# Attention passes, a local-window attention stack and a gated mixing pass

A Trainium2 kernel in raw Bass, and a series of changes to it. Each change is traced through the code, then its result is given.

The kernel runs layer norm and attention passes, a six-layer `local_stack` of windowed attention with a gated feed-forward, and a final gated mix. In `local_stack` every engine runs the same `layers` schedule: one `body` per batch and layer and a closing one, with four chunks of four heads, partly in `Fori` loops. The chunks are pipelined, so `live(c, lag, b, prev)` says whether a stage working `lag` chunks behind has work. The tensor engine writes four PSUM tensors `R[0]` to `R[3]`, the scalar and vector engines read them, Pool does SBUF arithmetic, and sync moves weights and bands. Within its block only semaphores order the engines; a `Tally` counts the waits taken through `next` and `settle` subtracts them afterwards.

## The inputs

The reference program's inputs, by name, type and shape:

~~~text
L0_attn_x: float32 [8, 512, 128]
L0_attn_Wq: float32 [128, 128]
L0_attn_bq: float32 [128]
L0_attn_Wk: float32 [128, 128]
L0_attn_bk: float32 [128]
L0_attn_Wv: float32 [128, 128]
L0_attn_bv: float32 [128]
L0_attn_Wo: float32 [128, 128]
L0_attn_bo: float32 [128]
L0_ffn_Wqkv: float32 [6, 128, 3072]
L0_ffn_q_scale: float32 [6, 64]
L0_ffn_k_scale: float32 [6, 64]
L0_ffn_Wo: float32 [6, 1024, 128]
L0_ffn_ln_g: float32 [6, 128]
L0_ffn_ln_b: float32 [6, 128]
L0_ffn_W1: float32 [6, 128, 682]
L0_ffn_b1: float32 [6, 682]
L0_ffn_W2: float32 [6, 341, 128]
L0_ffn_b2: float32 [6, 128]
L1_attn_Wq: float32 [128, 128]
L1_attn_bq: float32 [128]
L1_attn_Wk: float32 [128, 128]
L1_attn_bk: float32 [128]
L1_attn_Wv: float32 [128, 128]
L1_attn_bv: float32 [128]
L1_attn_Wp: float32 [128, 128]
L1_attn_bp: float32 [128]
L1_ffn_W_r: float32 [128, 128]
L1_ffn_W_k: float32 [128, 128]
L1_ffn_W_v: float32 [128, 128]
L1_ffn_mu_r: float32 [128]
L1_ffn_mu_k: float32 [128]
~~~

## The kernel

This version passes the check below. Parts that the changes do not touch are left out, as marked.

~~~python
import math
from contextlib import ExitStack, contextmanager
import numpy as np
import concourse.bass as bass
from concourse import mybir
F32 = mybir.dt.float32
BF16 = mybir.dt.bfloat16
I32 = mybir.dt.int32
ALU = mybir.AluOpType
ACT = mybir.ActivationFunctionType
AX = mybir.AxisListType
D = 128
NB = 8
T = 512
NT = T // 128
LN_EPS = 1e-5
H = 16
HD = D // H
SPLIT = 3
KROWS = SPLIT * SPLIT * HD
ROWS = KROWS + SPLIT
VW = 32
DEPTH = 6
DH = 64
HALF = DH // 2
INNER = H * DH
WIN = 32
NC = 4
CH = H // NC
KC = T + WIN
DI = int(D * 4 * 2 / 3)
FCH = [128, 128, DI - 256]
MASKED = -1e37
QK_SCALE = 8.0
NVEC = 13
RSQRT_MAGIC = float(0x5F3759DF)
# ... lines 37 to 39 left out
    def next(self, sem, n=1):
        count = self.used.get(sem.name, (sem, 0))[1] + n
        self.used[sem.name] = (sem, count)
        return count
    def settle(self, eng):
        for sem, count in self.used.values():
            if count:
                eng.sem_inc(sem, -count)
        self.used = {}
@contextmanager
def semaphore_set(nc, prefix):
    with ExitStack() as ctx:
        taken = []
        def sem(name):
            taken.append(ctx.enter_context(nc.semaphore(f"{prefix}_{name}")))
# ... lines 55 to 58 left out
            def _(sp):
                for s in taken:
                    sp.sem_clear(s)
# ... lines 62 to 75 left out
def layernorm_pass(nc, name, C, src, dst_parts):
    with ExitStack() as ctx:
        def sb(n, shape, dt=F32):
            return ctx.enter_context(nc.sbuf_tensor(f"{name}_{n}", shape, dt))
# ... lines 80 to 85 left out
        mean_ps = [ctx.enter_context(nc.psum_tensor(f"{name}_mean{i}", [D, T], F32)) for i in range(2)]
        var_ps = ctx.enter_context(nc.psum_tensor(f"{name}_varp", [D, NB * NT], F32))
        bc_ps = [ctx.enter_context(nc.psum_tensor(f"{name}_bc{i}", [D, T], F32)) for i in range(2)]
# ... lines 89 to 92 left out
        def _(pe):
            def mean(b):
                if b >= 2:
                    pe.wait_ge(centred, b - 1)
                nc.tensor.matmul(mean_ps[b % 2][:], C["inv"][:], src[:, b, :], start=True, stop=True).then_inc(mean_ready, 1)
            mean(0)
            for b in range(NB):
                if b + 1 < NB:
                    mean(b + 1)
                pe.wait_ge(squared, b + 1)
                for t in range(NT):
                    last = nc.tensor.matmul(var_ps[:, b * NT + t:b * NT + t + 1], sq[:, b % 2, 128 * t:128 * t + 128],
                                            C["inv"][:, 0:1], start=True, stop=True)
                last.then_inc(var_ready, 1)
            pe.wait_ge(rstd_ready, 1)
            for b in range(NB):
                if b >= 2:
                    pe.wait_ge(bc_used, b - 1)
                for t in range(NT):
                    last = nc.tensor.transpose(bc_ps[b % 2][:, 128 * t:128 * t + 128],
                                               rstd[:, b * NT + t:b * NT + t + 1].to_broadcast([128, 128]), C["ident"][:])
                last.then_inc(bc_ready, 1)
        @block.scalar
        def _(act):
            for b in range(NB):
                act.wait_ge(centred, b + 1)
                if b >= 2:
                    act.wait_ge(var_ready, b - 1)
                nc.scalar.activation(sq[:, b % 2, :], xc[:, b, :], ACT.Square).then_inc(squared, 1)
        @block.vector
        def _(v):
            tally = Tally()
            for b in range(NB):
                v.wait_ge(mean_ready, b + 1)
                nc.vector.tensor_tensor(xc[:, b, :], src[:, b, :], mean_ps[b % 2][:], ALU.subtract).then_inc(centred, 1)
            v.wait_ge(var_ready, NB)
            nc.vector.tensor_scalar(var[:], var_ps[:], LN_EPS, None, ALU.add).then_inc(step, 1)
            v.wait_ge(step, tally.next(step))
            rsqrt(nc, v, tally, step, var[:], tmp[:], rstd[:]).then_inc(rstd_ready, 1)
            for b in range(NB):
                v.wait_ge(bc_ready, b + 1)
                for part, dst in dst_parts(b):
                    last = nc.vector.tensor_tensor(dst, xc[part, b, :], bc_ps[b % 2][part, :], ALU.mult)
                last.then_inc(bc_used, 1)
def attention_pass(nc, name, C, x, xn, w, rope):
    wq_d, bqkv_d, wk_d, wv_d, bv_d, wo_d, bo_d = w
    with ExitStack() as ctx:
        def sb(n, shape, dt=F32):
            return ctx.enter_context(nc.sbuf_tensor(f"{name}_{n}", shape, dt))
# ... lines 142 to 165 left out
        scratch = [nc.dram_tensor(f"{name}_scr{i}", [2, SPLIT, D, T], BF16).ap() for i in range(2)]
        rscratch = [nc.dram_tensor(f"{name}_rscr{i}", [SPLIT, H // 2, T], BF16).ap() for i in range(2)]
        pair = [ctx.enter_context(nc.psum_tensor(f"{name}_pair{i}", [D, 2, T], F32)) for i in range(2)]
        st = [ctx.enter_context(nc.psum_tensor(f"{name}_st{i}", [D, T], F32)) for i in range(2)]
        op = [ctx.enter_context(nc.psum_tensor(f"{name}_o{i}", [D, T], F32)) for i in range(2)]
# ... lines 171 to 205 left out
        SC = HD ** -0.5
# ... lines 207 to 266 left out
        def _(pool):
            for i in range(2):
                nc.gpsimd.memset(ks[1 - i][64:ROWS], 1.0).then_inc(pool_step, 1)
            pool.wait_ge(pool_step, 2)
            pool.sem_inc(pool_step, -2)
            pool.sem_inc(ones_ready, 2)
            if rope is not None:
                pool.wait_ge(loaded_pool, 16)
            def unit(par, s, m, e, f):
                seen = Tally()
                def split_rows(wait):
                    pool.wait_ge(rows_ready, seen.next(rows_ready))
                    if wait:
                        pool.wait_ge(rparts_free, seen.next(rparts_free))
                    for i in range(SPLIT):
                        last = nc.gpsimd.tensor_copy(rparts[:, i, :], rows[:] if i == 0 else rleft[:])
                        if i < SPLIT - 1:
                            last.then_inc(pool_step, 1)
                            pool.wait_ge(pool_step, seen.next(pool_step))
                            nc.gpsimd.tensor_tensor(rleft[:], rows[:] if i == 0 else rleft[:], rparts[:, i, :],
                                                    ALU.subtract).then_inc(pool_step, 1)
                            pool.wait_ge(pool_step, seen.next(pool_step))
                    last.then_inc(rows_split, 1)
                    pool.drain().then_inc(rows_used, 1)
                if e is not None:
                    split_rows(True)
                if rope is not None and s is not None:
                    pool.wait_ge(qk_ready, seen.next(qk_ready))
                    pool.wait_ge(sin_ready, seen.next(sin_ready))
                    for a in range(2):
                        nc.gpsimd.tensor_tensor(qk[:, a, :], qk[:, a, :], cos[:], ALU.mult).then_inc(pool_step, 1)
                    for a in range(2):
                        pool.wait_ge(pool_step, seen.next(pool_step))
                        last = nc.gpsimd.tensor_tensor(qk[:, a, :], qk[:, a, :], rs[:, a, :], ALU.add)
                    last.then_inc(rotated, 1)
                if m is not None:
                    split_rows(e is not None)
                seen.settle(pool)
            program(pool, unit)
        @block.scalar
        def _(act):
            act.wait_ge(loaded_act, 16)
            def unit(par, s, m, e, f):
                seen = Tally()
                before = 0 if f is None else 2
                def exponentials(n, r):
                    act.wait_ge(st_ready, seen.next(st_ready))
                    if r == 0 and n - 1 + before > 0:
                        act.wait_ge(pv_done, n - 1 + before)
                    nc.scalar.activation(pt[n % 2][:, r, :], st[r % 2][:], ACT.Exp, scale=SC).then_inc(exp_done, 1)
                def output_copy(count, g):
                    act.wait_ge(pv_done, count)
# ... lines 319 to 355 left out
        def _(v):
# ... lines 357 to 362 left out
            v.sem_inc(dve_step, -4)
            v.wait_ge(loaded_dve, 32 if rope is None else 48)
            def unit(par, s, m, e, f):
                seen = Tally()
                def normalise(g):
# ... lines 368 to 371 left out
                    nc.vector.tensor_tensor(ot[:, :, 4 * HD * g:4 * HD * (g + 1)].rearrange("p t (r e) -> p t r e", r=4),
                                            o[:, :, :, 0:HD], rsum[:].unsqueeze(3).to_broadcast([D, NT, 4, HD]),
                                            ALU.mult).then_inc(pair_dve[1], 1)
                def split(k):
                    i = k // 2
                    src = qk if i == 0 else left
                    if k > 0:
                        v.wait_ge(split_step, seen.next(split_step))
                    if k % 2 == 0:
                        last = nc.vector.tensor_copy(parts[:, i], src[:])
                    else:
                        last = nc.vector.tensor_tensor(left[:], src[:], parts[:, i], ALU.subtract)
                    last.then_inc(qk_split if k == 2 * SPLIT - 2 else split_step, 1)
                def maxima(n, i):
                    v.wait_ge(s_ready, seen.next(s_ready))
# ... lines 387 to 389 left out
                for n in range(H):
# ... lines 391 to 396 left out
                    if m is not None and n == 2:
                        v.wait_ge(v_ready, seen.next(v_ready))
                        nc.vector.tensor_tensor(vt[par][:, :, :, 0:HD], pair[1][:, 0, :].rearrange("p (k h e) -> p k h e", k=NT, e=HD),
                                                bv[:].rearrange("p (h e) -> p h e", e=HD).unsqueeze(1).to_broadcast([D, NT, H, HD]),
                                                ALU.add).then_inc(pair_dve[1], 1)
                    if f is not None and n == 3:
                        v.wait_ge(wo_ready, seen.next(wo_ready))
                        nc.vector.scalar_tensor_tensor(out=x[:, f, :], in0=pair[1][:, 0, :], scalar=bo[:, 0:1], in1=x[:, f, :],
                                                       op0=ALU.add, op1=ALU.add).then_inc(pair_dve[1], 1)
                    if e is not None and n in (5, 9, 13):
                        normalise(n // 4 - 1)
# ... lines 408 to 425 left out
        def _(pe):
            pe.wait_ge(loaded_pe, 64 if rope is None else 80)
            due = {0: None, 1: None}
            def unit(par, s, m, e, f):
# ... lines 430 to 435 left out
                def claim(i, released_by):
                    read(i)
                    due[i] = released_by
# ... lines 439 to 544 left out
def local_stack(nc, C, xs, A):
    with ExitStack() as ctx:
        def sb(n, shape, dt=F32):
            return ctx.enter_context(nc.sbuf_tensor(f"l_{n}", shape, dt))
# ... lines 549 to 557 left out
        block4 = sb("block4", [D, CH])
        xc = sb("xc", [D, T])
        t = sb("t", [D, 4, T])
        u = [sb(f"u{i}", [D, 4, T]) for i in range(2)]
        sq = [sb(f"sq{a}", [D, 2, T]) for a in range(2)]
        sqs = [sb(f"sqs{a}", [D, T]) for a in range(2)]
        qn, kn = sb("qn", [D, 2, T]), sb("kn", [D, 2, T])
        kbd = [sb(f"kbd{i}", [D, CH, KC]) for i in range(2)]
        norm = sb("norm", [D, NT * 2 * CH + NT])
        rn = sb("rn", [D, NT * 2 * CH + NT])
        minus_half = sb("minus_half", [D, NT * 2 * CH + NT])
        NSS = NT * 2 * CH
        rnx = sb("rnx", [D, NSS, HALF])
        p = sb("p", [D, NT * CH, 2 * WIN])
        pt = [sb(f"pt{i}", [D, 2, NT * CH, WIN]) for i in range(2)]
        smax = sb("smax", [D, NT * CH])
        ssum = sb("ssum", [D, NT * CH])
        srec = sb("srec", [D, NT * CH])
        pbd = [sb(f"pbd{i}", [D, NT + 1, NT * CH * WIN]) for i in range(2)]
        va = [sb(f"va{c}", [D, NT, CH * DH]) for c in range(NC)]
        ot = sb("ot", [D, INNER // D, T])
        xcn, fsq = sb("xcn", [D, T]), sb("fsq", [D, T])
        xng, xnf = fsq, xc
        hid = [fsq, xcn, sb("hid2", [D, T])]
        R = [ctx.enter_context(nc.psum_tensor(f"l_r{i}", [D, 2, T], F32)) for i in range(4)]
        names = ("late_pe late_act late_dve late_free wqkv_free qkvec_free consts_pe consts_dve xc_ready q_dve q_act k_dve k_act v_act sq_free "
                 "r2_act r0_dve r1_dve r3_dve rq_ready ra_ready sq_sum ss_ready norm_read norm_ready rn_ready rnx_ready b_ready r0_dve_b "
                 "qn_ready kn_ready kbd_full s_ready t_ready p_ready rec_ready pn_ready pt_ready pt_free pbd_free "
                 "va_ready pv_ready ot_ready wo_ready x_ready mean_ready centred fsq_ready bc_ready xng_ready "
                 "xnf_ready g_ready a_ready gelu_ready h_ready f_ready ffn_done step pstep init mask_full").split()
        S = {n: sem(n) for n in names}
        wqkv_full, qkvec_full, pbd_full = ([sem(f"{n}{i}") for i in range(2)] for n in ("wqkv_full", "qkvec_full", "pbd_full"))
        block = ctx.enter_context(nc.Block())
        def layers(eng, body):
            def layer(par, l, last=False):
                body(par, l, "last layer" if last else "layer", 0, NB - 1)
                with eng.Fori(1, NB) as b:
                    body(par, l, None, b, b - 1)
            body(0, 0, "layer", 0, None)
            with eng.Fori(1, NB) as b:
                body(0, 0, None, b, b - 1)
            with eng.Fori(0, DEPTH // 2 - 1) as i:
                layer(1, 2 * i + 1)
                layer(0, 2 * i + 2)
            layer(1, DEPTH - 1, last=True)
            body(1, None, None, None, NB - 1)
        def live(c, lag, b, prev):
            return b is not None if c >= lag else prev is not None
        @block.sync
        def _(sp):
            sp.dma_start(p[:].rearrange("p a b -> p (a b)"), A["mask"]).then_inc(S["mask_full"], 16)
            sp.dma_start(block4[:], A["block4"]).then_inc(S["consts_pe"], 16)
            sp.dma_start(tab[:], A["tab"]).then_inc(S["consts_dve"], 16)
            def load_early(p, l):
                sp.dma_start(wqkv[p][:], A["wqkv"][l]).then_inc(wqkv_full[p], 16)
                sp.dma_start(qkvec[p][:], A["vec"][l][:, 0:4]).then_inc(qkvec_full[p], 16)
            def load_late(l):
                sp.dma_start(wo[:], A["wo"][l]).then_inc(S["late_pe"], 16)
                sp.dma_start(w1[:], A["w1"][l]).then_inc(S["late_pe"], 16)
                sp.dma_start(w2[:], A["w2"][l]).then_inc(S["late_pe"], 16)
                sp.dma_start(vec[:], A["vec"][l]).then_inc(S["late_dve"], 16)
                sp.dma_start(vec_act[:], A["vec"][l]).then_inc(S["late_act"], 16)
            load_early(0, 0)
            load_late(0)
            def body(par, l, start, b, prev):
                seen = Tally()
                if start == "layer":
                    if prev is not None:
                        sp.wait_ge(S["wqkv_free"], seen.next(S["wqkv_free"]))
                        sp.wait_ge(S["qkvec_free"], seen.next(S["qkvec_free"]))
                    load_early(1 - par, l + 1)
                for c in range(NC):
                    if live(c, 3, b, prev):
                        sp.wait_ge(S["pbd_free"], seen.next(S["pbd_free"]))
                        sp.sem_inc(S["pt_free"], 1)
                        sp.wait_ge(S["pt_ready"], seen.next(S["pt_ready"]))
                        band, turned = pbd[c % 2], pt[c % 2]
                        for w in range(4):
                            q = slice(32 * w, 32 * w + 32)
                            sp.dma_start(band[q, w, :], turned[q, 1].rearrange("p u i -> p (u i)")).then_inc(pbd_full[c % 2], 16)
                        for w in range(1, 4):
                            q, above = slice(32 * w, 32 * w + 32), slice(32 * w - 32, 32 * w)
                            sp.dma_start(band[above, w, :], turned[q, 0].rearrange("p u i -> p (u i)")).then_inc(pbd_full[c % 2], 16)
                        sp.dma_start(band[96:128, NT, 0:(NT - 1) * CH * WIN],
                                     turned[0:32, 0, CH:, :].rearrange("p u i -> p (u i)")).then_inc(pbd_full[c % 2], 16)
                    if live(c, 1, b, prev):
                        sp.wait_ge(S["kn_ready"], seen.next(S["kn_ready"]))
                        for i in range(2):
                            for r in range(CH):
                                q = slice(32 * r, 32 * r + 32)
                                sp.dma_start(kbd[i][q, r, WIN:KC], kn[q, i, :]).then_inc(S["kbd_full"], 16)
                if start and prev is not None:
                    sp.wait_ge(S["late_free"], seen.next(S["late_free"]))
                    load_late(l)
                seen.settle(sp)
            layers(sp, body)
        @block.gpsimd
        def _(pool):
            nc.gpsimd.memset(minus_half[:], -0.5).then_inc(S["pstep"], 1)
            pool.wait_ge(S["pstep"], 1)
            def body(par, l, start, b, prev):
                seen = Tally()
                def inverse_roots(has_ss, has_var):
                    lo, hi = (0 if has_ss else NSS), (NSS + NT if has_var else NSS)
                    pool.wait_ge(S["norm_ready"], seen.next(S["norm_ready"]))
                    nc.gpsimd.tensor_tensor(rn[:, lo:hi], norm[:, lo:hi], minus_half[:, lo:hi], ALU.pow).then_inc(S["rn_ready"], 1)
                for c in range(NC):
                    buf = c % 2
                    has_ss, has_var = live(c, 1, b, prev), c == 3 and prev is not None
                    if b is None and (has_ss or has_var):
                        inverse_roots(has_ss, has_var)
                    if b is not None:
                        for a in range(2):
                            if a == 1 and (has_ss or has_var):
                                inverse_roots(has_ss, has_var)
                            pool.wait_ge(S["rq_ready"], seen.next(S["rq_ready"]))
                            nc.gpsimd.tensor_tensor(u[buf][:, 2 * a, :], t[:, 0, :], t[:, 3, :], ALU.subtract)
                            nc.gpsimd.tensor_tensor(u[buf][:, 2 * a + 1, :], t[:, 2, :], t[:, 1, :], ALU.add).then_inc(S["ra_ready"], 1)
                        nc.gpsimd.tensor_tensor(sqs[0][:], sq[0][:, 0, :], sq[0][:, 1, :], ALU.add)
                        nc.gpsimd.tensor_tensor(sqs[1][:], sq[1][:, 0, :], sq[1][:, 1, :], ALU.add).then_inc(S["sq_sum"], 1)
                        pool.drain().then_inc(S["sq_free"], 1)
                    if c == NC - 1:
                        seen.settle(pool)
                    if live(c, 2, b, prev):
                        pool.wait_ge(S["rec_ready"], seen.next(S["rec_ready"]))
                        nc.gpsimd.tensor_tensor(p[:], p[:], srec[:].unsqueeze(2).to_broadcast([D, NT * CH, 2 * WIN]),
                                                ALU.mult).then_inc(S["pn_ready"], 1)
                seen.settle(pool)
            layers(pool, body)
        @block.scalar
        def _(act):
            act.sem_inc(S["sq_free"], 1)
            def body(par, l, start, b, prev):
                seen = Tally()
                if start and prev is not None:
                    act.sem_inc(S["late_act"], -16)
                if b is not None:
                    nc.scalar.activation(xc[:], xs[:, b, 0:T], ACT.Copy).then_inc(S["xc_ready"], 1)
                for c in range(NC):
                    if b is not None:
                        act.wait_ge(S["sq_free"], seen.next(S["sq_free"]))
                        act.wait_ge(S["q_act"], seen.next(S["q_act"]))
                        nc.scalar.activation(sq[0][:], R[0][:], ACT.Square).then_inc(S["q_dve"], 1)
                        act.wait_ge(S["k_act"], seen.next(S["k_act"]))
                        nc.scalar.activation(sq[1][:], R[1][:], ACT.Square).then_inc(S["k_dve"], 1)
                    if c == 3 and prev is not None:
                        act.wait_ge(S["centred"], seen.next(S["centred"]))
                        nc.scalar.activation(fsq[:], xcn[:], ACT.Square).then_inc(S["fsq_ready"], 1)
                    if b is not None:
                        act.wait_ge(S["v_act"], seen.next(S["v_act"]))
                        nc.scalar.activation(va[c][:], R[2][:].rearrange("p a (k f) -> p (a k) f", k=2), ACT.Copy).then_inc(S["va_ready"], 1)
                        act.drain().then_inc(S["r2_act"], 1)
                    if live(c, 1, b, prev) or (c == 3 and prev is not None):
                        act.wait_ge(S["rn_ready"], seen.next(S["rn_ready"]))
                        if live(c, 1, b, prev):
                            nc.scalar.activation(rnx[:], rn[:, 0:NSS].unsqueeze(2).to_broadcast([D, NSS, HALF]), ACT.Copy)\
                                .then_inc(S["rnx_ready"], 1)
                        else:
                            act.sem_inc(S["rnx_ready"], 1)
                    if c == 3 and b is not None and not start:
                        act.wait_ge(S["late_act"], 16)
                    if live(c, 2, b, prev):
                        act.wait_ge(S["t_ready"], seen.next(S["t_ready"]))
                        nc.scalar.activation(p[:], p[:], ACT.Exp, scale=QK_SCALE).then_inc(S["p_ready"], 1)
                    if c == 3 and prev is not None:
                        act.wait_ge(S["xng_ready"], seen.next(S["xng_ready"]))
                        nc.scalar.activation(xnf[:], xng[:], ACT.Identity, bias=vec_act[:, 9:10]).then_inc(S["xnf_ready"], 1)
                    if live(c, 3, b, prev):
                        act.wait_ge(S["pv_ready"], seen.next(S["pv_ready"]))
                        cc = (c - 3) % NC
                        nc.scalar.activation(ot[:, 2 * cc:2 * cc + 2, :], R[1][:], ACT.Copy).then_inc(S["ot_ready"], 1)
                    if c == 3 and prev is not None:
                        seen.settle(act)
                        for i, n in enumerate(FCH):
                            act.wait_ge(S["g_ready"], seen.next(S["g_ready"]))
                            nc.scalar.activation(hid[i][0:n, :], R[(2, 3, 0)[i]][0:n, 0, :], ACT.Gelu,
                                                 bias=vec_act[0:n, 10 + i:11 + i]).then_inc(S["gelu_ready"], 1)
                seen.settle(act)
            layers(act, body)
        @block.vector
        def _(v):
            v.wait_ge(S["mask_full"], 16)
            nc.vector.tensor_copy(mask[:], p[:].rearrange("p a b -> p (a b)").rearrange("p (a b) -> p a b", a=2))
            nc.vector.tensor_copy(ident16[:], C["ident"][:])
            for i in range(2):
                nc.vector.memset(kbd[i][:], 0.0)
            for i in range(2):
# ... lines 745 to 748 left out
            def body(par, l, start, b, prev):
# ... lines 750 to 755 left out
                def halves_of_pool():
                    if unread["ra"]:
                        v.wait_ge(S["ra_ready"], seen.next(S["ra_ready"]))
                        unread["ra"] = 0
                def rotate(a):
                    halves_of_pool()
                    for half in range(2):
                        last = nc.vector.scalar_tensor_tensor(out=t[:, 2 * half:2 * half + 2, :],
                                                              in0=R[a][:, half, :].unsqueeze(1).to_broadcast([D, 2, T]),
                                                              scalar=qkvec[par][:, 2 * a + half:2 * a + half + 1],
                                                              in1=tab[:, 2 * a:2 * a + 2, :], op0=ALU.mult, op1=ALU.mult)
                    last.then_inc(S["rq_ready"], 1)
                    unread["ra"] = 1
                    nc.vector.engine_nop().then_inc(S["r0_dve"] if a == 0 else S["r1_dve"], 1)
                def transpose_p(c):
                    if live(c, 3, b, prev):
# ... lines 772 to 775 left out
                for c in range(NC):
# ... lines 777 to 779 left out
                    if c == 3 and prev is not None:
                        v.wait_ge(S["wo_ready"], seen.next(S["wo_ready"]))
                        nc.vector.tensor_tensor(xs[0:64, prev, 0:T], xs[0:64, prev, 0:T], R[2][0:64, 0, :], ALU.add).then_inc(S["step"], 1)
                        nc.vector.tensor_tensor(xs[64:128, prev, 1:T + 1], xs[64:128, prev, 1:T + 1], R[2][64:128, 0, :],
                                                ALU.add).then_inc(S["x_ready"], 1)
                        v.wait_ge(S["step"], seen.next(S["step"]))
                        v.wait_ge(S["mean_ready"], seen.next(S["mean_ready"]))
                        nc.vector.tensor_tensor(xcn[:], xs[:, prev, 0:T], R[2][:, 1, :], ALU.subtract).then_inc(S["centred"], 1)
                    if b is not None:
                        v.wait_ge(S["q_dve"], seen.next(S["q_dve"]))
                        rotate(0)
                    has_ss, has_var = live(c, 1, b, prev), c == 3 and prev is not None
                    if has_ss or has_var:
                        v.wait_ge(S["ss_ready"], seen.next(S["ss_ready"]))
                        if has_ss:
                            last = nc.vector.tensor_scalar(norm[:, 0:NSS], R[3][:, 0, 0:NSS], 1e-24, None, ALU.max)
                        if has_var:
                            last = nc.vector.tensor_scalar(norm[:, NSS:], R[3][:, 1, 0:NT], LN_EPS, None, ALU.add)
                        last.then_inc(S["norm_ready"], 1)
                        nc.vector.engine_nop().then_inc(S["norm_read"], 1)
                    transpose_p(c)
                    if b is not None:
                        v.wait_ge(S["k_dve"], seen.next(S["k_dve"]))
                        rotate(1)
                    if live(c, 2, b, prev):
                        v.wait_ge(S["s_ready"], seen.next(S["s_ready"]))
                        sc = R[3][:].rearrange("p a b -> p (a b)").rearrange("p (u k) -> p u k", k=2 * WIN)
                        nc.vector.tensor_reduce(out=smax[:], in_=sc, op=ALU.max, axis=AX.X).then_inc(S["step"], 1)
                        v.wait_ge(S["step"], seen.next(S["step"]))
                        nc.vector.tensor_tensor(p[:], sc, smax[:].unsqueeze(2).to_broadcast([D, NT * CH, 2 * WIN]),
                                                ALU.subtract).then_inc(S["t_ready"], 1)
                        nc.vector.engine_nop().then_inc(S["r3_dve"], 1)
                    if has_var:
                        v.wait_ge(S["bc_ready"], seen.next(S["bc_ready"]))
                        nc.vector.scalar_tensor_tensor(out=xng[:], in0=xcn[:], scalar=vec[:, 4:5], in1=R[2][:, 0, :],
                                                       op0=ALU.mult, op1=ALU.mult).then_inc(S["xng_ready"], 1)
                    if has_ss:
                        v.wait_ge(S["b_ready"], seen.next(S["b_ready"]))
                        halves_of_pool()
                        for a, (dst, ready) in enumerate(((qn, "qn_ready"), (kn, "kn_ready"))):
                            nc.vector.tensor_tensor(dst[:], u[par1][:, 2 * a:2 * a + 2, :],
                                                    R[0][:, a, :].unsqueeze(1).to_broadcast([D, 2, T]), ALU.mult).then_inc(S[ready], 1)
                        nc.vector.engine_nop().then_inc(S["r0_dve_b"], 1)
                    if live(c, 2, b, prev):
                        v.wait_ge(S["p_ready"], seen.next(S["p_ready"]))
                        nc.vector.tensor_reduce(out=ssum[:], in_=p[:], op=ALU.add, axis=AX.X).then_inc(S["step"], 1)
                        v.wait_ge(S["step"], seen.next(S["step"]))
                        nc.vector.reciprocal(srec[:], ssum[:]).then_inc(S["rec_ready"], 1)
                    if c == 3:
                        if prev is not None:
                            for i, n in enumerate(FCH):
                                v.wait_ge(S["a_ready"], seen.next(S["a_ready"]))
                                v.wait_ge(S["gelu_ready"], seen.next(S["gelu_ready"]))
                                nc.vector.scalar_tensor_tensor(out=hid[i][0:n, :], in0=R[(2, 3, 0)[i]][0:n, 1, :],
                                                               scalar=vec[0:n, 5 + i:6 + i], in1=hid[i][0:n, :],
                                                               op0=ALU.add, op1=ALU.mult).then_inc(S["h_ready"], 1)
                            seen.settle(v)
                            v.wait_ge(S["f_ready"], seen.next(S["f_ready"]))
                            nc.vector.scalar_tensor_tensor(out=xs[0:64, prev, 0:T], in0=R[2][0:64, 0, :], scalar=vec[0:64, 8:9],
                                                           in1=xs[0:64, prev, 0:T], op0=ALU.add, op1=ALU.add)
                            nc.vector.scalar_tensor_tensor(out=xs[64:128, prev, 1:T + 1], in0=R[2][64:128, 0, :], scalar=vec[64:128, 8:9],
                                                           in1=xs[64:128, prev, 1:T + 1], op0=ALU.add, op1=ALU.add).then_inc(S["ffn_done"], 1)
                            if start:
                                v.drain().then_inc(S["late_free"], 1)
# ... lines 844 to 848 left out
        def _(pe):
# ... lines 850 to 853 left out
            def body(par, l, start, b, prev):
# ... lines 855 to 864 left out
                def claim(i, *released_by):
                    read(i)
                    due[i] = list(released_by)
# ... lines 868 to 872 left out
                for c in range(NC):
# ... lines 874 to 897 left out
                    if has_ss or has_var:
                        claim(3)
                        if has_ss:
                            pe.wait_ge(S["sq_sum"], seen.next(S["sq_sum"]))
                            for k in range(NT):
                                for a in range(2):
# ... lines 904 to 906 left out
                        if has_var:
                            pe.wait_ge(S["fsq_ready"], seen.next(S["fsq_ready"]))
                            for k in range(NT):
                                last = nc.tensor.matmul(R[3][:, 1, k:k + 1], fsq[:, 128 * k:128 * k + 128], C["inv"][:, 0:1],
                                                        start=True, stop=True)
                        last.then_inc(S["ss_ready"], 1)
                        due[3] = ["norm_read"]
                    if b is not None:
# ... lines 915 to 927 left out
                            nc.tensor.matmul(R[3][:, bank, :], ident16[:], mask[:, bank, :], start=True, stop=False, skip_group_check=True)
                            for w in range(8):
                                W, q = 8 * bank + w, 32 * (w % 4)
                                for half in range(2):
                                    last = nc.tensor.matmul(R[3][q:q + 32, bank, 256 * (w // 4):256 * (w // 4) + 256],
                                                            qn[:, half, WIN * W:WIN * W + WIN], kbd[half][:, :, WIN * W:WIN * W + 2 * WIN],
                                                            start=False, stop=(half == 1), skip_group_check=True)
                        last.then_inc(S["s_ready"], 1)
                    if has_ss or has_var:
                        pe.wait_ge(S["rnx_ready"], seen.next(S["rnx_ready"]))
                    if has_ss:
                        claim(0, "r0_dve_b")
                        for a in range(2):
                            for k in range(NT):
                                o = (k * 2 + a) * CH
                                last = nc.tensor.transpose(R[0][:, a, 128 * k:128 * k + 128],
                                                           rnx[:, o:o + CH, :].rearrange("p h i -> p (h i)"), C["ident"][:])
                        last.then_inc(S["b_ready"], 1)
                    if has_var:
                        claim(2)
# ... lines 948 to 973 left out
                    if c == 3 and prev is not None:
                        pe.wait_ge(S["xnf_ready"], seen.next(S["xnf_ready"]))
                        o = 0
                        for i, n in enumerate(FCH):
                            r = R[(2, 3, 0)[i]]
                            claim((2, 3, 0)[i])
                            for half in ((1, 0) if i == len(FCH) - 1 else (0, 1)):
                                w = o if half else DI + o
                                nc.tensor.matmul(r[0:n, half, :], w1[:, w:w + n], xnf[:], start=True,
                                                 stop=True).then_inc(S["a_ready" if half else "g_ready"], 1)
                            o += n
                        seen.settle(pe)
# ... lines 986 to 999 left out
def gated_mix_pass(nc, C, x, xn, wr_d, wk_d, wv_d, mu_d, out):
    with ExitStack() as ctx:
        def sb(n, shape, dt=F32):
            return ctx.enter_context(nc.sbuf_tensor(f"d_{n}", shape, dt))
# ... lines 1004 to 1011 left out
        r_ps, k_ps, v_ps = ([ctx.enter_context(nc.psum_tensor(f"d_{n}{p}", [D, T], F32)) for p in range(2)] for n in "rkv")
# ... lines 1013 to 1018 left out
        def _(sp):
            for dst, src in ((wr, wr_d), (wk, wk_d), (wv, wv_d)):
                sp.dma_start(dst[:], src).then_inc(w_pe, 16)
            sp.dma_start(mu[:], mu_d).then_inc(w_dve, 16)
            with sp.Fori(0, NB // 2) as i:
                for p in range(2):
                    sp.wait_ge(out_ready, p + 1)
                    sp.dma_start(out[:, 2 * i + p, :], res[p][:]).then_inc(stored, 16)
                sp.sem_inc(out_ready, -2)
                sp.wait_ge(stored, 32)
                sp.sem_inc(stored, -32)
                sp.sem_inc(res_free, 1)
        @block.scalar
        def _(act):
            act.wait_ge(comu_ready, 1)
            with act.Fori(0, NB // 2) as i:
                for p in range(2):
                    for a in range(2):
                        last = nc.scalar.activation(prev[p][a][:], xn[:, 2 * i + p, 0:T], ACT.Copy, scale=comu[:, a:a + 1])
                    last.then_inc(prev_ready, 1)
                for p in range(2):
                    act.wait_ge(r_ready, p + 1)
                    nc.scalar.activation(gate[p][:], r_ps[p][:], ACT.Sigmoid)
                    act.wait_ge(k_ready, p + 1)
                    nc.scalar.activation(act_k[p][:], k_ps[p][:], ACT.Relu).then_inc(relu_ready, 1)
                act.sem_inc(r_ready, -2)
                act.sem_inc(k_ready, -2)
        @block.vector
        def _(v):
            v.sem_inc(res_free, 1)
            v.wait_ge(w_dve, 16)
            nc.vector.tensor_scalar(comu[:], mu[:], -1.0, 1.0, ALU.mult, ALU.add).then_inc(comu_ready, 1)
            with v.Fori(0, NB // 2) as i:
                for p in range(2):
                    v.wait_ge(prev_ready, p + 1)
                    for a in range(2):
                        last = nc.vector.scalar_tensor_tensor(out=mix[p][a][:], in0=xn[:, 2 * i + p, 1:T + 1], scalar=mu[:, a:a + 1],
                                                              in1=prev[p][a][:], op0=ALU.mult, op1=ALU.add)
                    last.then_inc(mix_ready, 1)
                for p in range(2):
                    v.wait_ge(relu_ready, p + 1)
                    nc.vector.tensor_tensor(act_k[p][:], act_k[p][:], act_k[p][:], ALU.mult).then_inc(sq_ready, 1)
                v.wait_ge(res_free, 1)
                for p in range(2):
                    v.wait_ge(v_ready, p + 1)
                    nc.vector.tensor_tensor(res[p][:], v_ps[p][:], gate[p][:], ALU.mult).then_inc(step, 1)
                for p in range(2):
                    v.wait_ge(step, p + 1)
                    nc.vector.tensor_tensor(res[p][:], res[p][:], x[:, 2 * i + p, :], ALU.add).then_inc(out_ready, 1)
                for s, n in ((prev_ready, 2), (relu_ready, 2), (res_free, 1), (v_ready, 2), (step, 2)):
                    v.sem_inc(s, -n)
        @block.tensor
        def _(pe):
            pe.wait_ge(w_pe, 48)
            with pe.Fori(0, NB // 2) as i:
                for p in range(2):
                    pe.wait_ge(mix_ready, p + 1)
                    nc.tensor.matmul(r_ps[p][:], wr[:], mix[p][0][:], start=True, stop=True).then_inc(r_ready, 1)
                    nc.tensor.matmul(k_ps[p][:], wk[:], mix[p][1][:], start=True, stop=True).then_inc(k_ready, 1)
                for p in range(2):
                    pe.wait_ge(sq_ready, p + 1)
                    nc.tensor.matmul(v_ps[p][:], wv[:], act_k[p][:], start=True, stop=True).then_inc(v_ready, 1)
                pe.sem_inc(mix_ready, -2)
                pe.sem_inc(sq_ready, -2)
def make_constants(nc, C):
    with ExitStack() as ctx:
        step = ctx.enter_context(semaphore_set(nc, "const"))("step")
        block = ctx.enter_context(nc.Block())
        @block.gpsimd
        def _(pool):
            nc.gpsimd.memset(C["ident"][:], 0.0).then_inc(step, 1)
            nc.gpsimd.memset(C["inv"][:], 1.0 / D)
            pool.wait_ge(step, 1)
            nc.gpsimd.affine_select(out=C["ident"][:], in_=C["ident"][:], compare_op=ALU.not_equal, fill=1.0, base=0,
                                    pattern=[[-1, D]], channel_multiplier=1)
# ... lines 1094 to 1099 left out
            def _(eng):
                work(eng, done)
        else:
            @block.vector
            def _(eng):
                work(eng, done)
def model(nc, A, out):
    with ExitStack() as ctx:
        C = {"ident": ctx.enter_context(nc.sbuf_tensor("ident", [D, D], F32)),
             "inv": ctx.enter_context(nc.sbuf_tensor("inv", [D, D], F32))}
# ... lines 1110 to 1112 left out
        x_kept = nc.dram_tensor("x_kept", [D, NB, T], F32).ap()
        xs = ctx.enter_context(nc.sbuf_tensor("xs", [D, NB, T + 1], F32))
# ... lines 1115 to 1121 left out
        def attend(name, x, w, rope):
            with ExitStack() as c1:
                xn = c1.enter_context(nc.sbuf_tensor(f"{name}_xn", [D, NB, T], F32))
                layernorm_pass(nc, f"{name}_ln", C, x, lambda b: [(slice(0, D), xn[:, b, :])])
                attention_pass(nc, name, C, x, xn, w, rope)
        with ExitStack() as c1:
            x = c1.enter_context(nc.sbuf_tensor("x_first", [D, NB, T], F32))
# ... lines 1129 to 1137 left out
        x = ctx.enter_context(nc.sbuf_tensor("x_second", [D, NB, T], F32))
        copy("fetch", x[:], x_kept)
        def add_stack(v, done):
            for b in range(NB):
                for q, y in skewed(b):
                    nc.vector.tensor_tensor(x[q, b, :], x[q, b, :], y, ALU.add).then_inc(done, 1)
            v.wait_ge(done, 2 * NB)
        run_in_block(nc, "add_stack", "vector", add_stack)
        attend("a1", x, [A[k] for k in ("L1_wq", "L1_bqk", "L1_wk", "L1_wv", "L1_bv", "L1_wo", "L1_bo")],
               (A["cos1"], A["sin1"], A["turn1"]))
        xn = ctx.enter_context(nc.sbuf_tensor("d_xn", [D, NB, T + 1], F32))
# ... lines 1149 to 1158 left out
def layouts(inputs):
# ... lines 1160 to 1185 left out
    for i, n in enumerate(("L0_ffn_q_scale", "L0_ffn_k_scale")):
        for half in range(2):
            vec[:, :, 2 * i + half] = np.tile(g[n][:, HALF * half:HALF * half + HALF], (1, CH))
# ... lines 1189 to 1201 left out
    a["tab"] = np.stack([np.tile((m * f).T, (CH, 1)) for f in (scale, inv) for m in (cos, sin)], axis=1)
# ... lines 1203 to 1206 left out
    a["mask"] = np.concatenate([np.tile(m, (1, CH)) for m in tiles], axis=1).astype(np.float32) * np.float32(MASKED)
# ... lines 1208 to 1211 left out
def kernel(**inputs):
# ... lines 1213 to 1216 left out
    aps = {k: nc.dram_tensor(f"in_{k}", v.shape, mybir.dt.from_np(v.dtype), kind="ExternalInput").ap()
           for k, v in arrays.items()}
    out = nc.dram_tensor("out", (D, NB * T), F32, kind="ExternalOutput").ap()
# ... lines 1220 to 1223 left out
~~~

## The check

Each version is built for the chip and then run in the instruction-level simulator with its race detector on. The run must end, and the outputs must be finite and agree with the reference within bounds. A version can fail by a data race (a PSUM bank conflict among them), a semaphore race, a deadlock, NaN or inf, wrong values, a read of memory that it has not written, or a refusal by the build. The simulator fills memory that was never written with NaN and refuses most reads of bytes that still belong to an earlier tile.

## Change 1, to the kernel above

~~~diff
--- before.py
+++ after.py
@@ -564,8 +564,9 @@
         qn, kn = sb("qn", [D, 2, T]), sb("kn", [D, 2, T])
         kbd = [sb(f"kbd{i}", [D, CH, KC]) for i in range(2)]
         norm = sb("norm", [D, NT * 2 * CH + NT])
+        ntmp = sb("ntmp", [D, NT * 2 * CH + NT])
         rn = sb("rn", [D, NT * 2 * CH + NT])
-        minus_half = sb("minus_half", [D, NT * 2 * CH + NT])
+        seed = sb("seed", [D, NT * 2 * CH + NT])
         NSS = NT * 2 * CH
         rnx = sb("rnx", [D, NSS, HALF])
         p = sb("p", [D, NT * CH, 2 * WIN])
@@ -581,7 +582,7 @@
         hid = [fsq, xcn, sb("hid2", [D, T])]
         R = [ctx.enter_context(nc.psum_tensor(f"l_r{i}", [D, 2, T], F32)) for i in range(4)]
         names = ("late_pe late_act late_dve late_free wqkv_free qkvec_free consts_pe consts_dve xc_ready q_dve q_act k_dve k_act v_act sq_free "
-                 "r2_act r0_dve r1_dve r3_dve rq_ready ra_ready sq_sum ss_ready norm_read norm_ready rn_ready rnx_ready b_ready r0_dve_b "
+                 "r2_act r0_dve r1_dve r3_dve rq_ready ra_ready sq_sum ss_ready norm_read norm_ready log_ready seed_ready rn_ready rnx_ready b_ready r0_dve_b "
                  "qn_ready kn_ready kbd_full s_ready t_ready p_ready rec_ready pn_ready pt_ready pt_free pbd_free "
                  "va_ready pv_ready ot_ready wo_ready x_ready mean_ready centred fsq_ready bc_ready xng_ready "
                  "xnf_ready g_ready a_ready gelu_ready h_ready f_ready ffn_done step pstep init mask_full").split()
@@ -653,23 +654,12 @@
             layers(sp, body)
         @block.gpsimd
         def _(pool):
-            nc.gpsimd.memset(minus_half[:], -0.5).then_inc(S["pstep"], 1)
-            pool.wait_ge(S["pstep"], 1)
             def body(par, l, start, b, prev):
                 seen = Tally()
-                def inverse_roots(has_ss, has_var):
-                    lo, hi = (0 if has_ss else NSS), (NSS + NT if has_var else NSS)
-                    pool.wait_ge(S["norm_ready"], seen.next(S["norm_ready"]))
-                    nc.gpsimd.tensor_tensor(rn[:, lo:hi], norm[:, lo:hi], minus_half[:, lo:hi], ALU.pow).then_inc(S["rn_ready"], 1)
                 for c in range(NC):
                     buf = c % 2
-                    has_ss, has_var = live(c, 1, b, prev), c == 3 and prev is not None
-                    if b is None and (has_ss or has_var):
-                        inverse_roots(has_ss, has_var)
                     if b is not None:
                         for a in range(2):
-                            if a == 1 and (has_ss or has_var):
-                                inverse_roots(has_ss, has_var)
                             pool.wait_ge(S["rq_ready"], seen.next(S["rq_ready"]))
                             nc.gpsimd.tensor_tensor(u[buf][:, 2 * a, :], t[:, 0, :], t[:, 3, :], ALU.subtract)
                             nc.gpsimd.tensor_tensor(u[buf][:, 2 * a + 1, :], t[:, 2, :], t[:, 1, :], ALU.add).then_inc(S["ra_ready"], 1)
@@ -687,6 +677,7 @@
         @block.scalar
         def _(act):
             act.sem_inc(S["sq_free"], 1)
+            nc.scalar.preload_act_table_set("natural_log_exp_and_others")
             def body(par, l, start, b, prev):
                 seen = Tally()
                 if start and prev is not None:
@@ -707,9 +698,15 @@
                         act.wait_ge(S["v_act"], seen.next(S["v_act"]))
                         nc.scalar.activation(va[c][:], R[2][:].rearrange("p a (k f) -> p (a k) f", k=2), ACT.Copy).then_inc(S["va_ready"], 1)
                         act.drain().then_inc(S["r2_act"], 1)
-                    if live(c, 1, b, prev) or (c == 3 and prev is not None):
+                    has_ss, has_var = live(c, 1, b, prev), c == 3 and prev is not None
+                    if has_ss or has_var:
+                        lo, hi = (0 if has_ss else NSS), (NSS + NT if has_var else NSS)
+                        act.wait_ge(S["norm_ready"], seen.next(S["norm_ready"]))
+                        nc.scalar.activation(seed[:, lo:hi], norm[:, lo:hi], ACT.Ln).then_inc(S["log_ready"], 1)
+                        act.wait_ge(S["log_ready"], seen.next(S["log_ready"]))
+                        nc.scalar.activation(seed[:, lo:hi], seed[:, lo:hi], ACT.Exp, scale=-0.5).then_inc(S["seed_ready"], 1)
                         act.wait_ge(S["rn_ready"], seen.next(S["rn_ready"]))
-                        if live(c, 1, b, prev):
+                        if has_ss:
                             nc.scalar.activation(rnx[:], rn[:, 0:NSS].unsqueeze(2).to_broadcast([D, NSS, HALF]), ACT.Copy)\
                                 .then_inc(S["rnx_ready"], 1)
                         else:
@@ -732,6 +729,7 @@
                             act.wait_ge(S["g_ready"], seen.next(S["g_ready"]))
                             nc.scalar.activation(hid[i][0:n, :], R[(2, 3, 0)[i]][0:n, 0, :], ACT.Gelu,
                                                  bias=vec_act[0:n, 10 + i:11 + i]).then_inc(S["gelu_ready"], 1)
+                        nc.scalar.preload_act_table_set("natural_log_exp_and_others")
                 seen.settle(act)
             layers(act, body)
         @block.vector
@@ -791,6 +789,7 @@
                     has_ss, has_var = live(c, 1, b, prev), c == 3 and prev is not None
                     if has_ss or has_var:
                         v.wait_ge(S["ss_ready"], seen.next(S["ss_ready"]))
+                        lo, hi = (0 if has_ss else NSS), (NSS + NT if has_var else NSS)
                         if has_ss:
                             last = nc.vector.tensor_scalar(norm[:, 0:NSS], R[3][:, 0, 0:NSS], 1e-24, None, ALU.max)
                         if has_var:
@@ -801,6 +800,15 @@
                     if b is not None:
                         v.wait_ge(S["k_dve"], seen.next(S["k_dve"]))
                         rotate(1)
+                    if has_ss or has_var:
+                        a, y, w = norm[:, lo:hi], seed[:, lo:hi], ntmp[:, lo:hi]
+                        v.wait_ge(S["seed_ready"], seen.next(S["seed_ready"]))
+                        nc.vector.tensor_tensor(w, a, y, ALU.mult).then_inc(S["step"], 1)
+                        v.wait_ge(S["step"], seen.next(S["step"]))
+                        nc.vector.scalar_tensor_tensor(out=w, in0=w, scalar=-0.5, in1=y, op0=ALU.mult, op1=ALU.mult).then_inc(S["step"], 1)
+                        v.wait_ge(S["step"], seen.next(S["step"]))
+                        nc.vector.scalar_tensor_tensor(out=rn[:, lo:hi], in0=w, scalar=1.5, in1=y, op0=ALU.add, op1=ALU.mult)\
+                            .then_inc(S["rn_ready"], 1)
                     if live(c, 2, b, prev):
                         v.wait_ge(S["s_ready"], seen.next(S["s_ready"]))
                         sc = R[3][:].rearrange("p a b -> p (a b)").rearrange("p (u k) -> p u k", k=2 * WIN)
~~~

The change replaces Pool's `ALU.pow` in `inverse_roots` with `ACT.Ln` and `ACT.Exp` writing `seed`, followed by a refinement into `rn` on the vector engine, and adds two table preloads. Two things are to be checked: whether the waits on `norm_ready`, `seed_ready` and `rn_ready` form no cycle with the engines' other waits, and whether Pool overwrites `sqs` only after the tensor engine has read it.

The same test, `has_ss or has_var`, guards all three semaphores on both engines, so each gets one increment and one wait per such chunk: three in the first body, four in a trip with `b` and `prev`. `norm_ready` follows `ss_ready`, which needs `sq_sum` and, at `c == 3`, `fsq_ready`; the scalar engine posts `fsq_ready` above its `norm_ready` wait. `seed_ready` is awaited after `rotate(1)`, whose `k_dve` is also posted above that wait. `v_act` already stood ahead of the `rnx_ready` increment in the passing kernel, so the tensor engine posts it before waiting on `rnx_ready`. From `seed_ready`, only three vector instructions lead to `rn_ready`. `r3_dve`, which the vector engine posts after its `seed_ready` wait, follows its reads of `R[3]`, while `v_act` reports `R[2]`. The waits run one way.

Pool adds into `sqs` after its second `rq_ready` wait of a chunk. `rotate(1)` supplies that increment, and the vector engine issues it after its `ss_ready` wait. `ss_ready` sits on the last matmul of the previous chunk's sums or, under `has_var`, on a variance matmul issued after them. The Trainium skill's page "TensorE: Matmul & The Clock Gate" has matmuls complete in program order, so those reads have ended.

Verdict: it passes the check.

Result: the version passed the check.

## Change 2, on top of change 1

~~~diff
--- before.py
+++ after.py
@@ -729,7 +729,6 @@
                             act.wait_ge(S["g_ready"], seen.next(S["g_ready"]))
                             nc.scalar.activation(hid[i][0:n, :], R[(2, 3, 0)[i]][0:n, 0, :], ACT.Gelu,
                                                  bias=vec_act[0:n, 10 + i:11 + i]).then_inc(S["gelu_ready"], 1)
-                        nc.scalar.preload_act_table_set("natural_log_exp_and_others")
                 seen.settle(act)
             layers(act, body)
         @block.vector
~~~

The change removes the `preload_act_table_set("natural_log_exp_and_others")` call that follows the `ACT.Gelu` loop, and keeps the one before `layers(act, body)`. Two things are to be checked: whether every `ACT.Ln` that runs after a `ACT.Gelu`, across loop back edges included, finds a table set that holds it, and whether `seed` stays accurate enough for `rn` under whichever sets are loaded.

In a trip with `b` and `prev`, the scalar engine runs `ACT.Ln` in each of four chunks and three `ACT.Gelu` at the end of `c == 3`. The next `ACT.Ln` is therefore at `c == 0` of the following trip or body. The Trainium skill's page "ScalarE: Activation LUTs" says that a compiler pass puts a load before every activation that needs one, and its page on activation tables says that loads are placed per block, so a loop body carries its own. The code relies on this already: no printed line preloads a set for `ACT.Gelu`, and the first kernel's `ACT.Exp` on `p` follows the previous trip's `ACT.Gelu` without any preload. The removed call is not needed to supply the set.

The refinement forms `w` as a·y, then -0.5·a·y², then `rn` as (w + 1.5)·y. A seed with relative error e leaves about 1.5e². The 400 ULP budget of exp, about 4.8e-5, becomes 3.4e-9, under fp32 rounding. Even e = 1e-3 would leave only 1.5e-6.

Verdict: it passes the check.

Result: the version passed the check.

## Change 3, on top of change 1

~~~diff
--- before.py
+++ after.py
@@ -677,7 +677,6 @@
         @block.scalar
         def _(act):
             act.sem_inc(S["sq_free"], 1)
-            nc.scalar.preload_act_table_set("natural_log_exp_and_others")
             def body(par, l, start, b, prev):
                 seen = Tally()
                 if start and prev is not None:
~~~

The change removes the `preload_act_table_set("natural_log_exp_and_others")` call before `layers(act, body)`, and keeps the one after the `ACT.Gelu` loop. Two things are to be checked: whether the first `ACT.Ln` into `seed`, before any `ACT.Gelu` has run, finds a table set that holds it, and whether each `Fori` body has the set it needs both on first entry and on its back edge.

The first body is `body(0, 0, "layer", 0, None)`. At `c == 0`, `live(0, 1, b, prev)` is false because `prev` is None, so the first `ACT.Ln` stands at `c == 1`, behind only `ACT.Copy` and `ACT.Square` in this body. No preload precedes it in this block. The Trainium skill's page "ScalarE: Activation LUTs" states that a compiler pass puts a load before every activation that needs one. `ACT.Gelu` depends on the same pass, since no printed line preloads a gelu set. The first `ACT.Ln` is covered.

The first `Fori(1, NB)` is entered from that body, which holds `ACT.Ln` and `ACT.Exp` but no `ACT.Gelu`. Its back edge leaves a trip with `prev` set, which ends in three `ACT.Gelu` and the kept preload. Inside `layer`, the `Fori` entry follows a body with `prev` equal to `NB - 1`, ending the same way. The skill's page on activation tables has loads placed per block, so each loop body is served on either edge.

Verdict: it passes the check.

Result: the version passed the check.

## Change 4, on top of change 1

~~~diff
--- before.py
+++ after.py
@@ -942,7 +942,7 @@
                                                             start=False, stop=(half == 1), skip_group_check=True)
                         last.then_inc(S["s_ready"], 1)
                     if has_ss or has_var:
-                        pe.wait_ge(S["rnx_ready"], seen.next(S["rnx_ready"]))
+                        pe.wait_ge(S["rn_ready"], seen.next(S["rn_ready"]))
                     if has_ss:
                         claim(0, "r0_dve_b")
                         for a in range(2):
~~~

The change makes the tensor engine wait on `rn_ready` instead of `rnx_ready` before the transposes of `rnx` and the work under `has_var`. Two things are to be checked: whether the scalar engine's copy into `rnx` is complete before the tensor engine reads it, and whether `rn_ready` and `rnx_ready` keep consistent counts given which engines increment, wait on and settle each.

`rn_ready` is incremented by the vector engine's last refinement instruction, which writes `rn`. The scalar engine waits on that semaphore and only then starts the copy of `rn` into `rnx`, 32 × 32 = 1024 elements per partition, whose completion increments `rnx_ready`. The tensor engine now waits on `rn_ready` too, so one increment releases the writer of `rnx` and its reader together. `claim(0, "r0_dve_b")` guards `R[0]`, and at `c == 1` of the first body the scalar engine's next signal after the copy comes in the following chunk. There the eight transposes may read `rnx[:, o:o + CH, :]` while its first copy is running: a data race.

The counts break as well. A trip with `b` and `prev` increments `rn_ready` four times, yet `seen.settle(act)` and `seen.settle(pe)` each subtract four, while `rnx_ready` keeps its increments with no tensor wait to settle them. That fault needs a settle, and the transposes of `c == 1` precede the first one, so the race on `rnx` is met first.

Verdict: it fails with a data race.

Result: the version failed with a data race.

~~~text
RaceCondition: Single-core race (core 0)
READ(l_rnx) without proper synchronization with prior op WRITE(l_rnx) which is Activation instruction #618, but this READ is only synchronized with Activation instructions through #617.
Prior Instruction I-6401 : ACT Activation wait:S[l_rn_ready]>=1 out=[dt.float32@l_rnx_set:[[1024, 128], [1, 1024]]] in=[dt.float32@l_rn_set:[[36, 128], [1, 32], [0, 32]], 0, 1, 0] func=ActivationFunctionType.Copy  update:S[l_rnx_ready]++1
Current Instruction I-8825 :  PE Matmult wait:S[l_r0_dve]>=2 out=[dt.float32@l_r0_set:[[1024, 128], [1, 128]]] in=[dt.float32@ident_set:[[128, 128], [1, 128]], dt.float32@l_rnx_set:[[1024, 128], [1, 128]]] start_tensor_calc=True stop_tensor_calc=True is_transpose=True tile_size=(128, 128) tile_position=(0, 0) 
~~~
